# A change to a kernel

A Trainium2 kernel in raw Bass. Each change is traced through the code before it is run; then its result is given, and at the end why.

## The inputs

From the reference program:

~~~python
kernel_name = 'mk_conv_attn_hybrid_d2_conv_nhwc256_r4_ff904c'
~~~

The reference program's inputs, by name, type and shape:

~~~text
x: float32 [2, 16, 16, 64]
L0_conv_in_proj_w: float32 [64, 256]
L0_conv_conv_w: float32 [128, 128, 3, 3]
L0_conv_conv_b: float32 [128]
L0_conv_xproj_w: float32 [192, 128]
L0_conv_dt_w: float32 [4, 128, 16]
L0_conv_dt_b: float32 [4, 128]
L0_conv_A_logs: float32 [4, 128, 16]
L0_conv_Ds: float32 [4, 128]
L0_conv_out_proj_w: float32 [128, 64]
L1_attn_Wq: float32 [64, 64]
L1_attn_bq: float32 [64]
L1_attn_Wk: float32 [64, 64]
L1_attn_bk: float32 [64]
L1_attn_Wv: float32 [64, 64]
L1_attn_bv: float32 [64]
L1_ffn_router_w: float32 [8, 64]
L1_ffn_w1: float32 [8, 682, 64]
L1_ffn_w2: float32 [8, 64, 682]
L1_ffn_w3: float32 [8, 682, 64]
~~~

## The kernel

This version passes the check below. Parts that the changes do not touch are left out, as marked.

~~~python
import concourse.bass as bass
from concourse import mybir
from contextlib import ExitStack
FP32 = mybir.dt.float32
BF16 = mybir.dt.bfloat16
FP32R = mybir.dt.float32r
ALU = mybir.AluOpType
ACT = mybir.ActivationFunctionType
AX = mybir.AxisListType
B, H, W, C = 2, 16, 16, 64
L = H * W
T = B * L
P = 128
NT = T // P
D = 2 * C
N = 16
R = 16
K = 4
G = 32
E = 8
HID = 682
BODY = 4
LAG = 4
PAIRS = E // 2
STEPS = -(-2 * HID // P)
SHARED = HID // P
CUT = HID - SHARED * P
GROUPS = SHARED + 1
ORDER = [t for j in range(SHARED) for t in (j, SHARED + 1 + j)] + [SHARED]
TAPS = 9
WARM_UP = 10
REACH = 3
WIN = P + 4
NEG = -1.0e30
def hybrid_kernel(nc, x_grp, x_chan, x_tok, in_proj, conv_w, conv_b, xproj, dt_wb, a_logs, d_skip,
                  out_proj, w_qkv, w_router, w_up, w_down, out):
    ctx = ExitStack()
    with ctx:
        def sb(name, shape, dt=FP32):
            return ctx.enter_context(nc.sbuf_tensor(name, shape, dt))
        def sem(name):
            return ctx.enter_context(nc.semaphore(name))
        ps = ctx.enter_context(nc.psum_tensor("ps", [P, 8, 512], FP32))
# ... lines 44 to 52 left out
        a_log = sb("a_log", [D, K * N])
        a_exp = sb("a_exp", [D, K * N])
        a_neg = sb("a_neg", [D, K * N])
# ... lines 56 to 63 left out
        flip = sb("flip", [D, D])
# ... lines 65 to 78 left out
        bc = sb("bc", [3 * 2 * N, 2, T], BF16)
        minus = sb("minus", [3 * 2 * N, 2 * 3 * 2 * N], BF16)
        ex = sb("ex", [D, K, T])
        rd = sb("rd", [D, 3, T])
        delta = sb("delta", [D, 2, T])
        du = sb("du", [D, 2, T])
# ... lines 85 to 131 left out
        lg = [si[:, 0], si[:, 1], ysb[:], gl[:, 3]]
        gy = sb("gy", [P, NT, 2, C])
        above = {1: gy[:].rearrange("p t e c -> p (t e c)"), 2: gl[:, 1], 3: gl[:, 2]}
# ... lines 135 to 145 left out
        dve_step = sem("dve_step")
# ... lines 147 to 151 left out
        rounding_ready = sem("rounding_ready")
        above_kept = sem("above_kept")
# ... lines 154 to 157 left out
        flip_ready = sem("flip_ready")
        xi_ready, xi_padded, conv_ready, u_ready, z_done = (
            sem(n) for n in ("xi_ready", "xi_padded", "conv_ready", "u_ready", "z_done"))
        dtr_ready, dtr_kept, proj_ready, rest_ready, part_kept = (
            sem(n) for n in ("dtr_ready", "dtr_kept", "proj_ready", "rest_ready", "part_kept"))
        aexp_ready, aneg_ready, diag_ready = (sem(n) for n in ("aexp_ready", "aneg_ready", "diag_ready"))
        dt_ready, abs_ready, ex_ready, log_ready, delta_ready, du_ready = (
            sem(n) for n in ("dt_ready", "abs_ready", "ex_ready", "log_ready", "delta_ready", "du_ready"))
# ... lines 166 to 182 left out
        def tile_rows(s):
            return min(P, 2 * HID - ORDER[s] * P)
        def groups_through(S):
            return GROUPS * (S // STEPS) + S % STEPS // 2 + 1
        block = ctx.enter_context(nc.Block())
        def driven(q):
            return ps[:, BANKS_IN[q], :]
        def wait(eng, s, value):
            if isinstance(value, int) and value <= 0:
                return
            eng.wait_ge(s, value)
        def states_loop(eng, body):
            for k in range(K):
                body(k, 0)
                with eng.Fori(1, N // BODY - 1) as i:
                    body(k, i)
                body(k, N // BODY - 1)
        BANK_B, BANK_XP, BANK_C, BANK_Y = 0, 2, 4, 6
        BANKS_DT = (7, 3, 4, 6)
        BANKS_DTR = (5, 1)
        BANKS_IN = (0, 1, 3, 7)
        BANK_WARM = 4
        PRM_IN = 16 * 7
        BANK_H, BANK_O = 0, 6
        @block.sync
        def _(sp):
            sp.dma_start(xg[:], x_grp).then_inc(x_in, 16)
# ... lines 210 to 213 left out
            sp.dma_start(b_conv[:], conv_b).then_inc(prm_in, 16)
            sp.dma_start(a_log[:], a_logs).then_inc(prm_in, 16)
            sp.dma_start(dsk[:], d_skip).then_inc(prm_in, 16)
            sp.wait_ge(dt_zero, 1)
# ... lines 218 to 225 left out
            def load_raw(pair):
                for half in range(2):
                    sp.dma_start(wraw[half * C:(half + 1) * C, pair % 2],
                                 w_up[:, pair]).then_inc(raw_in[pair % 2], 16)
# ... lines 230 to 260 left out
        def _(pool):
            done = [0]
            def step(ins):
                done[0] += 1
                ins.then_inc(pool_step, 1)
            def wait_steps():
                pool.wait_ge(pool_step, done[0])
            step(nc.gpsimd.memset(sel_grp[:], 0.0))
            step(nc.gpsimd.memset(ident[:], 0.0))
# ... lines 270 to 287 left out
            step(nc.gpsimd.affine_select(out=minus[:], in_=minus[:], compare_op=ALU.is_ge, fill=0.0,
                                         base=-2 * N, pattern=[[-2 * N, 2], [0, 6 * N]], channel_multiplier=1))
            pool.wait_ge(prm_in, PRM_IN)
            for k in range(K):
                half, odd = k // 2, k % 2
# ... lines 293 to 297 left out
            step(nc.gpsimd.iota(rank[:], pattern=[[-1, E]], base=E, channel_multiplier=0,
                                allow_small_or_imprecise_dtypes=True))
            for sign in (1, -1):
                wait_steps()
                step(nc.gpsimd.affine_select(out=band[:], in_=band[:], compare_op=ALU.is_ge, fill=NEG, base=REACH,
                                             pattern=[[sign * (L - WIN - P), 2], [sign, WIN]], channel_multiplier=-sign))
            step(nc.gpsimd.memset(pr[:], 0.0))
            step(nc.gpsimd.memset(eps[:], 1e-5))
            for k in range(1, K):
                pool.wait_ge(ex_ready, k + 1)
                if k == 3:
                    pool.wait_ge(delta_ready, 1)
                nc.gpsimd.tensor_scalar(rd[:, k % 3, :], ex[:, k, :], 1.0, -1.0, ALU.add, ALU.add).then_inc(rounding_ready, 1)
                pool.wait_ge(rounding_ready, 2 * k - 1)
                nc.gpsimd.tensor_tensor(rd[:, k % 3, :], ex[:, k, :], rd[:, k % 3, :], ALU.subtract).then_inc(rounding_ready, 1)
            def prepare(k, part):
                rounding = rd[:, k % 3, :]
                if part == 0:
                    pool.wait_ge(rounding_ready, 2 * k)
                    pool.wait_ge(above_kept, len(above))
                    nc.gpsimd.tensor_tensor(rounding, above[k], rounding, ALU.add).then_inc(all_but_ln, 1)
                elif part == 1:
                    pool.wait_ge(all_but_ln, k)
                    pool.wait_ge(log_ready, k + 1)
                    nc.gpsimd.tensor_tensor(delta[:, k % 2, :], rounding, lg[k], ALU.add).then_inc(delta_ready, 1)
                elif part == 2:
                    pool.wait_ge(delta_ready, k + 1)
                    pool.wait_ge(u_ready, K)
                    nc.gpsimd.tensor_tensor(du[:, k % 2, :], delta[:, k % 2, :], u[:, k, :], ALU.mult).then_inc(du_ready, 1)
            def body(k, i):
                for q in range(BODY):
                    n = k * N + BODY * i + q
                    wait(pool, scanned, n + 1)
                    if q % 2 == 0:
                        wait(pool, c_kept, k * N // 2 + BODY // 2 * i + q // 2 + 1)
                    wait(pool, summed, n - BODY + 1)
                    nc.gpsimd.tensor_tensor(hc[:, q], hs[:, q], cs[:, q], ALU.mult).then_inc(weighted, 1)
                    if k + 1 < K and isinstance(i, int) and i == 0:
                        prepare(k + 1, q)
            states_loop(nc.gpsimd, body)
            pool.wait_ge(weighted, K * N)
            for pair in range(PAIRS):
                to = wup if pair < 2 else wnext
                pool.wait_ge(raw_in[pair % 2], 32 * (pair // 2 + 1))
                if pair == 2:
                    pool.wait_ge(y_ready, 1)
                if pair >= 2:
                    nc.gpsimd.tensor_copy(to[:, pair % 2], wraw[:, pair % 2]).then_inc(w_rounded, 1)
                pool.wait_ge(w_rounded, pair + 1)
                nc.gpsimd.tensor_tensor(to[C:2 * C, pair % 2], wraw[C:2 * C, pair % 2],
                                        to[C:2 * C, pair % 2].bitcast(FP32), ALU.subtract
                                        ).then_inc(slot_ready[pair] if pair < 2 else w_split, 1)
                if pair < 2:
                    pool.wait_ge(slot_ready[pair], 1)
                else:
                    pool.wait_ge(w_split, pair - 1)
        @block.scalar
        def _(act):
            nc.scalar.preload_act_table_set("sqrt_and_others")
            act.wait_ge(dve_step, 3)
            nc.scalar.activation(sd_g[:], mr_g[:, 1:2], ACT.Sqrt).then_inc(sd_ready, 1)
            nc.scalar.preload_act_table_set("silu_and_others")
# ... lines 360 to 365 left out
            act.wait_ge(xi_ready, 2)
            nc.scalar.activation(zs[:], ps[:, 1, :], ACT.Silu).then_inc(z_done, 1)
            act.wait_ge(prm_in, PRM_IN)
            act.wait_ge(conv_ready, 1)
            nc.scalar.activation(u[:, 0, :], ps[:, 2, :], ACT.Silu, bias=b_conv[:]).then_inc(u_ready, 1)
            def by_columns(ap, inner):
                return ap.rearrange(f"p (b {inner}) -> p b w h", b=B, h=H, w=W)
            nc.scalar.activation(by_columns(u[:, 2, :], "w h"), by_columns(ps[:, 2, :], "h w"), ACT.Silu,
                                 bias=b_conv[:]).then_inc(u_ready, 1)
            nc.scalar.preload_act_table_set("exp_and_others")
            nc.scalar.activation(a_exp[:], a_log[:], ACT.Exp).then_inc(aexp_ready, 1)
            def keep_dtr(half):
                act.wait_ge(dtr_ready, half + 1)
                nc.scalar.activation(dtr[0:2 * R, half, :], ps[0:2 * R, BANKS_DTR[half], :], ACT.Copy).then_inc(dtr_kept, 1)
            def keep_part(k, part):
                if isinstance(part, int) and part == 0:
                    act.wait_ge(proj_ready, k + 1)
                else:
                    act.wait_ge(rest_ready, 2 * k + part)
                nc.scalar.activation(bc[:, k % 2, :], ps[0:6 * N, BANK_XP if k else BANK_B, :], ACT.Copy).then_inc(part_kept, 1)
            def exp_part(k):
                act.wait_ge(abs_ready, k + 1)
                nc.scalar.activation(ex[:, k, :], ex[:, k, :], ACT.Exp, scale=-1.0).then_inc(ex_ready, 1)
            keep_dtr(0)
            keep_part(0, 0)
            keep_dtr(1)
            exp_part(0)
            keep_part(0, 1)
            for k in range(1, K):
                exp_part(k)
                if k == 2:
                    keep_part(0, 2)
            nc.scalar.preload_act_table_set("natural_log")
            for k in range(K):
                act.wait_ge(ex_ready, k + 1)
                nc.scalar.activation(lg[k], ex[:, k, :], ACT.Ln, bias=1.0).then_inc(log_ready, 1)
            act.wait_ge(u_ready, 3)
            nc.scalar.activation(by_columns(u[:, 3, :], "w h"), by_columns(ps[:, BANK_XP, :], "h w"),
                                 ACT.Copy).then_inc(u_ready, 1)
            nc.scalar.preload_act_table_set("exp_and_others")
            def body(k, i):
                if isinstance(i, int) and i == 0:
                    act.wait_ge(delta_ready, k + 1)
                for q in range(BODY):
                    n = k * N + BODY * i + q
                    wait(act, scanned, n - BODY + 1)
                    col = BODY * i + q
                    nc.scalar.activation(da[:, q, :, 1:L],
                                         delta[:, k % 2, :].rearrange("p (b l) -> p b l", b=B)[:, :, 1:L], ACT.Exp,
                                         scale=a_neg[:, bass.ds(k * N + col, 1)]).then_inc(da_ready, 1)
                    if q % 2:
                        g = k * N // 2 + BODY // 2 * i + q // 2
                        two = slice(q - 1, q + 1)
                        act.wait_ge(c_ready, g + 1)
                        wait(act, weighted, k * N + BODY * i + q - BODY + 1)
                        nc.scalar.activation(cs[:, two], ps[:, BANK_C:BANK_C + 2, :], ACT.Copy).then_inc(c_kept, 1)
                    if q == 2 and k + 1 < K and not (isinstance(i, int) and i == N // BODY - 1):
                        keep_part(k + 1, i)
            act.wait_ge(aneg_ready, 1)
            act.wait_ge(da_zero, 1)
            states_loop(nc.scalar, body)
            nc.scalar.preload_act_table_set("sqrt_and_others")
            for pair in range(2):
                act.wait_ge(raw_in[pair], 32)
                nc.scalar.activation(wup[:, pair], wraw[:, pair], ACT.Copy).then_inc(w_rounded, 1)
            act.wait_ge(var_ready, NT)
            nc.scalar.activation(sd[:], mv[:, :, 1], ACT.Sqrt, bias=eps[:]).then_inc(sdt_ready, 1)
            nc.scalar.preload_act_table_set("exp_and_others")
            act.wait_ge(tnT_ready, 2)
            nc.scalar.activation(tnT[0:C, L:T], ps[0:C, 3, 0:L], ACT.Copy).then_inc(tnT_kept, 1)
            act.wait_ge(qk_ready, 1)
            nc.scalar.activation(qT[:], ps[0:C, 0, :], ACT.Copy).then_inc(q_kept, 1)
            act.wait_ge(v_ready, 1)
            nc.scalar.activation(v[:], ps[:, 4, 0:NT * C].rearrange("p (t c) -> p t c", t=NT), ACT.Copy).then_inc(v_kept, 1)
            for t in range(NT):
                act.wait_ge(mx_ready, t // 2 + 1)
# ... lines 442 to 444 left out
            act.wait_ge(prT_ready, 2)
            nc.scalar.activation(prT[:, 2:4], ps[:, 1, :], ACT.Copy).then_inc(prT_kept_a, 1)
            nc.scalar.preload_act_table_set("sqrt_and_others")
            act.wait_ge(var_ready, 2 * NT)
            nc.scalar.activation(sd[:], mv[:, :, 1], ACT.Sqrt, bias=eps[:]).then_inc(sdt_ready, 1)
            nc.scalar.preload_act_table_set("exp_and_others")
            act.wait_ge(fT_ready, 1)
            nc.scalar.activation(fT[:], ps[0:C, 2, :], ACT.Copy).then_inc(fT_kept, 1)
            act.wait_ge(lsub_ready, 1)
            nc.scalar.activation(le[:], lo[:], ACT.Exp).then_inc(le_ready, 1)
            nc.scalar.preload_act_table_set("silu_and_others")
            def keep_pair(pair):
                act.wait_ge(down_done, GROUPS * (pair + 1))
                wait(act, yT_ready, pair)
                nc.scalar.activation(ysb[:], ps[:, BANK_O + pair % 2, :], ACT.Copy).then_inc(y_kept, 1)
            for pair in range(PAIRS):
                for s in range(STEPS):
                    S = STEPS * pair + s
# ... lines 463 to 471 left out
        def _(dve):
            done = [0]
            def chain(ins):
                done[0] += 1
                ins.then_inc(dve_step, 1)
                dve.wait_ge(dve_step, done[0])
            nc.vector.memset(gl[:, 0, 0:T // 2], 0.0).then_inc(warm_set, 1)
            nc.vector.memset(w_dt[0:2 * R], 0.0).then_inc(dt_zero, 1)
# ... lines 480 to 498 left out
            dve.wait_ge(prm_in, PRM_IN)
            dve.wait_ge(pool_step, 8)
            for half in range(K // 2):
                chain(nc.vector.tensor_scalar(d_cross[:, half, :], ident[:], dsk[:, 2 * half:2 * half + 1], None, ALU.mult))
                nc.vector.scalar_tensor_tensor(d_cross[:, half, :], flip[:], dsk[:, 2 * half + 1:2 * half + 2],
                                               d_cross[:, half, :], ALU.mult, ALU.add).then_inc(diag_ready, 1)
            dve.wait_ge(aexp_ready, 1)
            nc.vector.tensor_scalar(a_neg[:], a_exp[:], -1.0, None, ALU.mult).then_inc(aneg_ready, 1)
            def step(ins):
                done[0] += 1
                ins.then_inc(dve_step, 1)
                return done[0]
            def prepare_first():
                rounding = rd[:, 0, :]
                dve.wait_ge(ex_ready, 1)
                chain(nc.vector.tensor_scalar(rounding, ex[:, 0, :], 1.0, -1.0, ALU.add, ALU.add))
                chain(nc.vector.tensor_tensor(rounding, ex[:, 0, :], rounding, ALU.subtract))
                mark = step(nc.vector.scalar_tensor_tensor(rounding, ps[:, BANKS_DT[0], :], 0.0, rounding, ALU.max, ALU.add))
                keep_above(2)
                dve.wait_ge(flip_ready, 1)
                nc.vector.tensor_copy(u[:, 1, :], ps[:, BANK_XP, :]).then_inc(u_ready, 1)
                dve.wait_ge(dve_step, mark)
                dve.wait_ge(log_ready, 1)
                nc.vector.tensor_tensor(delta[:, 0, :], rounding, lg[0], ALU.add).then_inc(delta_ready, 1)
                dve.wait_ge(delta_ready, 1)
                dve.wait_ge(u_ready, 1)
                nc.vector.tensor_tensor(du[:, 0, :], delta[:, 0, :], u[:, 0, :], ALU.mult).then_inc(du_ready, 1)
            def body(k, i):
                if isinstance(i, int) and i == 0:
                    dve.wait_ge(du_ready, k + 1)
                def times_b(q):
                    n = k * N + BODY * i + q
                    dve.wait_ge(b_ready, n + 1)
                    nc.vector.tensor_tensor(driven(q), driven(q), du[:, k % 2, :], ALU.mult).then_inc(b_used, 1)
                def scan(q):
                    n = k * N + BODY * i + q
                    dve.wait_ge(da_ready, n + 1)
                    dve.wait_ge(b_used, n + 1)
                    wait(dve, weighted, n - BODY + 1)
                    nc.vector.tensor_tensor_scan(hs[:, q, :], da[:, q].rearrange("p b l -> p (b l)"),
                                                 driven(q), 0.0, ALU.mult, ALU.add).then_inc(scanned, 1)
                times_b(0)
                for q in range(1, BODY):
                    times_b(q)
                    scan(q - 1)
                scan(BODY - 1)
            for k in range(K):
                dve.wait_ge(dt_ready, k + 1)
                nc.vector.tensor_scalar(ex[:, k, :].bitcast(mybir.dt.int32),
                                        ps[:, BANKS_DT[k], :].bitcast(mybir.dt.int32), 0x7FFFFFFF, None,
                                        ALU.bitwise_and).then_inc(abs_ready, 1)
            def keep_above(k):
                nc.vector.tensor_scalar(above[k], ps[:, BANKS_DT[k], :], 0.0, None, ALU.max).then_inc(above_kept, 1)
            keep_above(3)
            prepare_first()
            keep_above(1)
            states_loop(nc.vector, body)
            dve.wait_ge(y_ready, 1)
            dve.wait_ge(z_done, 1)
            for b in range(B):
                one = slice(b * L, (b + 1) * L)
                nc.vector.tensor_tensor(yg[:, one], ps[:, BANK_Y, one], zs[:, one], ALU.mult).then_inc(yg_ready, 1)
            dve.wait_ge(op_ready, 1)
            dve.wait_ge(xt_in, 16)
            def over(ap, n):
                return ap.unsqueeze(2).broadcast_to([P, NT, n])
            def layer_norm(src, turn):
                for t in range(NT):
                    last = step(nc.vector.bn_stats(st[:, t, :], src[:, t, :]))
                dve.wait_ge(dve_step, last)
                for t in range(NT):
                    aggregated = nc.vector.bn_aggr(mv[:, t, :], st[:, t, :])
# ... lines 571 to 592 left out
            for b in range(B):
# ... lines 594 to 597 left out
                chain(nc.vector.tensor_reduce(mx[:, two], sc[:, two, :], AX.X, ALU.max))
                nc.vector.tensor_scalar(nm[:, two], mx[:, two], -(C ** -0.5), None, ALU.mult).then_inc(mx_ready, 1)
            dve.wait_ge(prT_ready, 1)
            nc.vector.tensor_copy(prT[:, 0:2], ps[:, 0, :].rearrange("p (t k q) -> p t k q", t=2, k=2)).then_inc(prT_kept_d, 1)
# ... lines 602 to 612 left out
            dve.wait_ge(f_split, 1)
            nc.vector.tensor_tensor(fl[:], ps[:, 2, :], fh[:].bitcast(FP32), ALU.subtract).then_inc(f_split, 1)
            dve.wait_ge(lo_ready, NT)
            lps = ps[:, 7, 0:NT * E].rearrange("p (t e) -> p t e", t=NT)
            chain(nc.vector.tensor_reduce(g1[:], lps, AX.X, ALU.max))
            nc.vector.tensor_tensor(lo[:], lps, over(g1[:], E), ALU.subtract).then_inc(lsub_ready, 1)
            ranks = rank[:].unsqueeze(1).broadcast_to([P, NT, E])
            def softmax():
                dve.wait_ge(le_ready, 1)
                chain(nc.vector.tensor_reduce(g2[:], le[:], AX.X, ALU.add))
                chain(nc.vector.reciprocal(g3[:], g2[:]))
                chain(nc.vector.tensor_tensor(pb[:], le[:], over(g3[:], E), ALU.mult))
            def largest(src, top):
                chain(nc.vector.tensor_reduce(top[:], src[:], AX.X, ALU.max))
                chain(nc.vector.tensor_tensor(key[:], src[:], over(top[:], E), ALU.is_equal))
                chain(nc.vector.tensor_tensor(key[:], key[:], ranks, ALU.mult))
            def lowest_index(one_hot):
                chain(nc.vector.tensor_reduce(g1[:], key[:], AX.X, ALU.max))
                chain(nc.vector.tensor_tensor(one_hot[:], key[:], over(g1[:], E), ALU.is_equal))
            def renorm():
                chain(nc.vector.tensor_tensor(g2[:], m1[:], m2[:], ALU.add))
                chain(nc.vector.tensor_scalar(g2[:], g2[:], 1e-9, None, ALU.add))
                chain(nc.vector.reciprocal(g3[:], g2[:]))
# ... lines 636 to 653 left out
            def add_pair(pair):
                dve.wait_ge(yT_ready, pair + 1)
                g_ap = gate[:, :, 2 * pair:2 * pair + 2].unsqueeze(3).broadcast_to([P, NT, 2, C])
                nc.vector.tensor_tensor(gy[:], ps[:, BANK_O + pair % 2, :].rearrange("p (t e c) -> p t e c", t=NT, e=2),
                                        g_ap, ALU.mult).then_inc(y_added, 1)
                dve.wait_ge(y_added, 2 * pair + 1)
                if pair < PAIRS - 1:
                    nc.vector.tensor_tensor(acc[:], acc[:], gy[:], ALU.add).then_inc(y_added, 1)
                    dve.wait_ge(y_added, 2 * pair + 2)
            dve.wait_ge(acc_set, 2)
            for pair in range(PAIRS):
                for s in range(STEPS):
                    S = STEPS * pair + s
# ... lines 667 to 670 left out
                    nc.vector.tensor_tensor(gl[0:rows, S % 4, :], ps[0:rows, BANK_H + 2 * (S % 3) + 1, :],
                                            si[0:rows, S % 2, :], ALU.mult).then_inc(glu_ready, 1)
                    if pair == 0:
                        gate_step(s)
# ... lines 675 to 678 left out
            chain(nc.vector.tensor_tensor(t2[:], gy[:, :, 0, :], gy[:, :, 1, :], ALU.add))
            nc.vector.tensor_tensor(res[:], t1[:], t2[:], ALU.add).then_inc(res_ready, 1)
        @block.tensor
        def _(pe):
            def keep_warm(count, bank=BANK_WARM):
                for _ in range(count):
                    nc.tensor.matmul(ps[:, bank, :], warm[:, 0:P], warm[:], start=True, stop=True)
# ... lines 686 to 696 left out
            for half in range(2):
                nc.tensor.matmul(ps[:, half, :], w_in[:, half * D:(half + 1) * D], xn[:], start=True,
                                 stop=True).then_inc(xi_ready, 1)
            pe.wait_ge(xi_padded, B)
            pe.wait_ge(conv_in, 16)
# ... lines 702 to 705 left out
            last.then_inc(conv_ready, 1)
            def dt_rows(half):
                nc.tensor.matmul(ps[0:2 * R, BANKS_DTR[half], :], w_xp[:, half, 0:2 * R], u[:, 2 * half, :], start=True,
                                 stop=True).then_inc(dtr_ready, 1)
            def project(k):
                nc.tensor.matmul(ps[0:6 * N, BANK_XP if k else BANK_B, :], w_rep[:, k, :], u[:, 2 * (k // 2), :], start=True,
                                 stop=True).then_inc(proj_ready, 1)
            def take_off(k, part):
                pe.wait_ge(part_kept, 3 * k + part)
                nc.tensor.matmul(ps[0:6 * N, BANK_XP if k else BANK_B, :], minus[:, bass.ds(6 * N * part - 6 * N, 6 * N)],
                                 bc[:, k % 2, :], start=False, stop=True, skip_group_check=True).then_inc(rest_ready, 1)
            def dt_product(k):
                nc.tensor.matmul(ps[:, BANKS_DT[k], :], w_dt[:, k, :], dtr[:, k // 2, :], start=True,
                                 stop=True).then_inc(dt_ready, 1)
            def skip(half):
                nc.tensor.matmul(ps[:, BANK_Y, :], d_cross[:, half, :], u[:, 2 * half, :], start=(half == 0), stop=False)
            def sum_state(q, n):
                wait(pe, weighted, n + 1)
                last_state = isinstance(n, int) and n == K * N - 1
                nc.tensor.matmul(ps[:, BANK_Y, :], ident[:], hc[:, q % BODY, :], start=False,
                                 stop=last_state).then_inc(y_ready if last_state else summed, 1)
            def body(k, i):
                peeled = i if isinstance(i, int) else None
                if peeled == 0:
                    pe.wait_ge(part_kept, 3 * (k + 1))
                for q in range(BODY):
                    n = k * N + BODY * i + q
                    if k == 0 and peeled == 0 and q == 2:
                        pe.wait_ge(above_kept, len(above))
                    wait(pe, scanned, n - BODY + 1)
                    nc.tensor.matmul(driven(q),
                                     sel_row[:, bass.ds(BODY * i + q, 1)].broadcast_to([6 * N, D]),
                                     bc[:, k % 2, :], start=True, stop=True).then_inc(b_ready, 1)
                    if q % 2 == 0:
                        wait(pe, c_kept, k * N // 2 + BODY // 2 * i + q // 2)
                        for p in (q, q + 1):
                            last = nc.tensor.matmul(ps[:, BANK_C + p % 2, :],
                                                    sel_row[:, bass.ds(N + BODY * i + p, 1)].broadcast_to([6 * N, D]),
                                                    bc[:, k % 2, :], start=True, stop=True)
                        last.then_inc(c_ready, 1)
                    if not (isinstance(n, int) and n < LAG):
                        sum_state(q - LAG, n - LAG)
                    if q == 1 and k + 1 < K:
                        if peeled == 0:
                            if k == 0:
                                pe.wait_ge(delta_ready, 1)
                                keep_warm(5, BANKS_DT[0])
                                pe.wait_ge(u_ready, K)
                            project(k + 1)
                        elif peeled is None:
                            take_off(k + 1, i)
            pe.wait_ge(u_ready, 1)
            pe.wait_ge(prm_in, PRM_IN)
            dt_rows(0)
            pe.wait_ge(pool_step, 13 + 6 * K)
            project(0)
            pe.wait_ge(u_ready, 2)
            pe.wait_ge(z_done, 1)
            dt_rows(1)
            pe.wait_ge(dtr_kept, 1)
            pe.wait_ge(dtr_set, 1)
            pe.wait_ge(mrc_copied, 1)
            dt_product(0)
            dt_product(1)
            pe.wait_ge(dtr_kept, 2)
            dt_product(2)
            take_off(0, 1)
            dt_product(3)
            take_off(0, 2)
            pe.wait_ge(diag_ready, K // 2)
            nc.tensor.matmul(ps[:, BANK_XP, :], flip[:], u[:, 0, :], start=True, stop=True).then_inc(flip_ready, 1)
            pe.wait_ge(above_kept, 1)
            skip(0)
            skip(1)
            pe.wait_ge(above_kept, 2)
            states_loop(nc.tensor, body)
            for n in range(K * N - LAG, K * N):
                sum_state(n, n)
            keep_warm(3)
            pe.wait_ge(out_in, 16)
            for t in range(NT):
                pe.wait_ge(yg_ready, t // 2 + 1)
                last = nc.tensor.matmul(ps[:, 0, t * C:(t + 1) * C], yg[:, t * P:(t + 1) * P], w_out[:], start=True, stop=True)
            last.then_inc(op_ready, 1)
            keep_warm(12)
# ... lines 791 to 799 left out
            for j in range(2):
                nc.tensor.matmul(ps[0:C, 2 * j, :], wqkv[:, j, :], tnT[:], start=True, stop=True).then_inc(qk_ready, 1)
            for t in range(NT):
                last = nc.tensor.matmul(ps[:, 4, t * C:(t + 1) * C], tnT[:, t * P:(t + 1) * P], wqkv[:, 2, :], start=True, stop=True)
# ... lines 804 to 837 left out
            for t in range(NT):
                nc.tensor.matmul(ps[:, 7, t * E:(t + 1) * E], fT[0:C, t * P:(t + 1) * P], w_rt[:], start=True,
                                 stop=True).then_inc(lo_ready, 1)
            def ups(pair, s):
                S = STEPS * pair + s
# ... lines 843 to 866 left out
            def turn_pair(pair):
                pe.wait_ge(y_kept, pair + 1)
                for t in range(NT):
                    last = nc.tensor.transpose(ps[:, BANK_O + pair % 2, t * P:(t + 1) * P], ysb[:, t * P:(t + 1) * P],
                                               ident[:])
                last.then_inc(yT_ready, 1)
# ... lines 873 to 885 left out
def kernel(**inputs):
# ... lines 887 to 913 left out
    for name, a in laid.items():
        a = _np.ascontiguousarray(a)
        arrays[f"{name}_dram"] = a
        args.append(nc.dram_tensor(f"{name}_dram", a.shape, _mybir.dt.from_np(a.dtype), kind="ExternalInput").ap())
    args.append(nc.dram_tensor("out_dram", (P, NT, C), _mybir.dt.float32, kind="ExternalOutput").ap())
# ... lines 919 to 922 left out
~~~

## The check

Each version is built for the chip and then run in the instruction-level simulator with its race detector on. The run must end, and the outputs must be finite and agree with the reference within bounds. A version can fail by a data race, a semaphore race, a deadlock, NaN or inf, wrong values, a read of memory that it has not written, or a refusal by the build. The simulator fills memory that was never written with NaN and refuses most reads of bytes that still belong to an earlier tile.

## Change 1, to the kernel above

~~~diff
--- before.py
+++ after.py
@@ -191,16 +191,20 @@
             if isinstance(value, int) and value <= 0:
                 return
             eng.wait_ge(s, value)
-        def states_loop(eng, body):
+        def states_loop(eng, body, written_out=()):
             for k in range(K):
                 body(k, 0)
-                with eng.Fori(1, N // BODY - 1) as i:
-                    body(k, i)
+                if k in written_out:
+                    for i in range(1, N // BODY - 1):
+                        body(k, i)
+                else:
+                    with eng.Fori(1, N // BODY - 1) as i:
+                        body(k, i)
                 body(k, N // BODY - 1)
         BANK_B, BANK_XP, BANK_C, BANK_Y = 0, 2, 4, 6
-        BANKS_DT = (7, 3, 4, 6)
-        BANKS_DTR = (5, 1)
-        BANKS_IN = (0, 1, 3, 7)
+        BANKS_DT = (7, 3, 2, 2)
+        BANKS_DTR = (5, 2)
+        BANKS_IN = (0, 1, 7, 3)
         BANK_WARM = 4
         PRM_IN = 16 * 7
         BANK_H, BANK_O = 0, 6
@@ -303,18 +307,21 @@
                                              pattern=[[sign * (L - WIN - P), 2], [sign, WIN]], channel_multiplier=-sign))
             step(nc.gpsimd.memset(pr[:], 0.0))
             step(nc.gpsimd.memset(eps[:], 1e-5))
-            for k in range(1, K):
-                pool.wait_ge(ex_ready, k + 1)
-                if k == 3:
-                    pool.wait_ge(delta_ready, 1)
-                nc.gpsimd.tensor_scalar(rd[:, k % 3, :], ex[:, k, :], 1.0, -1.0, ALU.add, ALU.add).then_inc(rounding_ready, 1)
-                pool.wait_ge(rounding_ready, 2 * k - 1)
-                nc.gpsimd.tensor_tensor(rd[:, k % 3, :], ex[:, k, :], rd[:, k % 3, :], ALU.subtract).then_inc(rounding_ready, 1)
+            def rounding_of(k, part):
+                rounding = rd[:, k % 3, :]
+                if part == 0:
+                    pool.wait_ge(ex_ready, k + 1)
+                    if k == 3:
+                        pool.wait_ge(delta_ready, 1)
+                    nc.gpsimd.tensor_scalar(rounding, ex[:, k, :], 1.0, -1.0, ALU.add, ALU.add).then_inc(rounding_ready, 1)
+                else:
+                    pool.wait_ge(rounding_ready, 2 * k - 1)
+                    nc.gpsimd.tensor_tensor(rounding, ex[:, k, :], rounding, ALU.subtract).then_inc(rounding_ready, 1)
             def prepare(k, part):
                 rounding = rd[:, k % 3, :]
                 if part == 0:
                     pool.wait_ge(rounding_ready, 2 * k)
-                    pool.wait_ge(above_kept, len(above))
+                    pool.wait_ge(above_kept, k)
                     nc.gpsimd.tensor_tensor(rounding, above[k], rounding, ALU.add).then_inc(all_but_ln, 1)
                 elif part == 1:
                     pool.wait_ge(all_but_ln, k)
@@ -322,7 +329,7 @@
                     nc.gpsimd.tensor_tensor(delta[:, k % 2, :], rounding, lg[k], ALU.add).then_inc(delta_ready, 1)
                 elif part == 2:
                     pool.wait_ge(delta_ready, k + 1)
-                    pool.wait_ge(u_ready, K)
+                    pool.wait_ge(u_ready, (3, 2, 4)[k - 1])
                     nc.gpsimd.tensor_tensor(du[:, k % 2, :], delta[:, k % 2, :], u[:, k, :], ALU.mult).then_inc(du_ready, 1)
             def body(k, i):
                 for q in range(BODY):
@@ -332,9 +339,38 @@
                         wait(pool, c_kept, k * N // 2 + BODY // 2 * i + q // 2 + 1)
                     wait(pool, summed, n - BODY + 1)
                     nc.gpsimd.tensor_tensor(hc[:, q], hs[:, q], cs[:, q], ALU.mult).then_inc(weighted, 1)
-                    if k + 1 < K and isinstance(i, int) and i == 0:
-                        prepare(k + 1, q)
-            states_loop(nc.gpsimd, body)
+                    if k == 0:
+                        if n == 3:
+                            prepare(1, 0)
+                        elif n == 5:
+                            prepare(1, 1)
+                        elif n == 12:
+                            prepare(1, 2)
+                        elif n == 13:
+                            rounding_of(2, 0)
+                        elif n == 15:
+                            rounding_of(2, 1)
+                    elif k == 1:
+                        if n == N + 1:
+                            rounding_of(3, 0)
+                        elif n == N + 3:
+                            rounding_of(3, 1)
+                        elif n == N + 5:
+                            prepare(2, 0)
+                        elif n == N + 8:
+                            prepare(2, 1)
+                        elif n == N + 10:
+                            prepare(2, 2)
+                    elif k == 2:
+                        if n == 2 * N + 1:
+                            prepare(3, 0)
+                        elif n == 2 * N + 3:
+                            prepare(3, 1)
+                        elif n == 2 * N + 6:
+                            prepare(3, 2)
+            rounding_of(1, 0)
+            rounding_of(1, 1)
+            states_loop(nc.gpsimd, body, (0, 1, 2))
             pool.wait_ge(weighted, K * N)
             for pair in range(PAIRS):
                 to = wup if pair < 2 else wnext
@@ -372,36 +408,38 @@
                 return ap.rearrange(f"p (b {inner}) -> p b w h", b=B, h=H, w=W)
             nc.scalar.activation(by_columns(u[:, 2, :], "w h"), by_columns(ps[:, 2, :], "h w"), ACT.Silu,
                                  bias=b_conv[:]).then_inc(u_ready, 1)
-            nc.scalar.preload_act_table_set("exp_and_others")
-            nc.scalar.activation(a_exp[:], a_log[:], ACT.Exp).then_inc(aexp_ready, 1)
             def keep_dtr(half):
                 act.wait_ge(dtr_ready, half + 1)
                 nc.scalar.activation(dtr[0:2 * R, half, :], ps[0:2 * R, BANKS_DTR[half], :], ACT.Copy).then_inc(dtr_kept, 1)
             def keep_part(k, part):
-                if isinstance(part, int) and part == 0:
+                if part == 0:
                     act.wait_ge(proj_ready, k + 1)
                 else:
                     act.wait_ge(rest_ready, 2 * k + part)
-                nc.scalar.activation(bc[:, k % 2, :], ps[0:6 * N, BANK_XP if k else BANK_B, :], ACT.Copy).then_inc(part_kept, 1)
+                nc.scalar.activation(bc[:, k % 2, :], ps[0:6 * N, BANK_XP, :], ACT.Copy).then_inc(part_kept, 1)
+            def magnitude(k):
+                act.wait_ge(dt_ready, k + 1)
+                nc.scalar.activation(ex[:, k, :], ps[:, BANKS_DT[k], :], ACT.Abs).then_inc(abs_ready, 1)
+            def keep_above(k):
+                act.wait_ge(dt_ready, k + 1)
+                nc.scalar.activation(above[k], ps[:, BANKS_DT[k], :], ACT.Relu).then_inc(above_kept, 1)
             def exp_part(k):
                 act.wait_ge(abs_ready, k + 1)
                 nc.scalar.activation(ex[:, k, :], ex[:, k, :], ACT.Exp, scale=-1.0).then_inc(ex_ready, 1)
-            keep_dtr(0)
-            keep_part(0, 0)
-            keep_dtr(1)
-            exp_part(0)
-            keep_part(0, 1)
-            for k in range(1, K):
-                exp_part(k)
-                if k == 2:
-                    keep_part(0, 2)
-            nc.scalar.preload_act_table_set("natural_log")
-            for k in range(K):
+            def log_part(k):
                 act.wait_ge(ex_ready, k + 1)
                 nc.scalar.activation(lg[k], ex[:, k, :], ACT.Ln, bias=1.0).then_inc(log_ready, 1)
-            act.wait_ge(u_ready, 3)
-            nc.scalar.activation(by_columns(u[:, 3, :], "w h"), by_columns(ps[:, BANK_XP, :], "h w"),
-                                 ACT.Copy).then_inc(u_ready, 1)
+            def keep_flipped(k):
+                act.wait_ge(flip_ready, (k + 1) // 2)
+                nc.scalar.activation(u[:, k, :], ps[:, BANK_XP, :], ACT.Copy).then_inc(u_ready, 1)
+            keep_dtr(0)
+            nc.scalar.preload_act_table_set("exp_and_others")
+            nc.scalar.activation(a_exp[:], a_log[:], ACT.Exp).then_inc(aexp_ready, 1)
+            exp_part(0)
+            exp_part(1)
+            nc.scalar.preload_act_table_set("natural_log")
+            log_part(0)
+            log_part(1)
             nc.scalar.preload_act_table_set("exp_and_others")
             def body(k, i):
                 if isinstance(i, int) and i == 0:
@@ -413,17 +451,49 @@
                     nc.scalar.activation(da[:, q, :, 1:L],
                                          delta[:, k % 2, :].rearrange("p (b l) -> p b l", b=B)[:, :, 1:L], ACT.Exp,
                                          scale=a_neg[:, bass.ds(k * N + col, 1)]).then_inc(da_ready, 1)
+                    if k == 0 and n == 1:
+                        keep_above(1)
                     if q % 2:
                         g = k * N // 2 + BODY // 2 * i + q // 2
                         two = slice(q - 1, q + 1)
                         act.wait_ge(c_ready, g + 1)
                         wait(act, weighted, k * N + BODY * i + q - BODY + 1)
                         nc.scalar.activation(cs[:, two], ps[:, BANK_C:BANK_C + 2, :], ACT.Copy).then_inc(c_kept, 1)
-                    if q == 2 and k + 1 < K and not (isinstance(i, int) and i == N // BODY - 1):
-                        keep_part(k + 1, i)
+                    if k == 0:
+                        if n == 2:
+                            keep_dtr(1)
+                        elif n == 5:
+                            magnitude(2)
+                        elif n == 6:
+                            keep_above(2)
+                        elif n == 8:
+                            magnitude(3)
+                        elif n == 9:
+                            keep_above(3)
+                        elif n == 10:
+                            exp_part(2)
+                        elif n == 11:
+                            keep_flipped(1)
+                        elif n == 12:
+                            exp_part(3)
+                        elif n >= 13:
+                            keep_part(1, n - 13)
+                    elif k == 1:
+                        if n == N + 6:
+                            nc.scalar.preload_act_table_set("natural_log")
+                            log_part(2)
+                            log_part(3)
+                            nc.scalar.preload_act_table_set("exp_and_others")
+                        elif n in (N + 3, N + 10, N + 13):
+                            keep_part(2, (N + 3, N + 10, N + 13).index(n))
+                    elif k == 2:
+                        if n == 2 * N + 2:
+                            keep_flipped(3)
+                        elif n in (2 * N + 6, 2 * N + 9, 2 * N + 12):
+                            keep_part(3, (2 * N + 6, 2 * N + 9, 2 * N + 12).index(n))
             act.wait_ge(aneg_ready, 1)
             act.wait_ge(da_zero, 1)
-            states_loop(nc.scalar, body)
+            states_loop(nc.scalar, body, (0, 1, 2))
             nc.scalar.preload_act_table_set("sqrt_and_others")
             for pair in range(2):
                 act.wait_ge(raw_in[pair], 32)
@@ -502,27 +572,10 @@
                 chain(nc.vector.tensor_scalar(d_cross[:, half, :], ident[:], dsk[:, 2 * half:2 * half + 1], None, ALU.mult))
                 nc.vector.scalar_tensor_tensor(d_cross[:, half, :], flip[:], dsk[:, 2 * half + 1:2 * half + 2],
                                                d_cross[:, half, :], ALU.mult, ALU.add).then_inc(diag_ready, 1)
-            dve.wait_ge(aexp_ready, 1)
-            nc.vector.tensor_scalar(a_neg[:], a_exp[:], -1.0, None, ALU.mult).then_inc(aneg_ready, 1)
             def step(ins):
                 done[0] += 1
                 ins.then_inc(dve_step, 1)
                 return done[0]
-            def prepare_first():
-                rounding = rd[:, 0, :]
-                dve.wait_ge(ex_ready, 1)
-                chain(nc.vector.tensor_scalar(rounding, ex[:, 0, :], 1.0, -1.0, ALU.add, ALU.add))
-                chain(nc.vector.tensor_tensor(rounding, ex[:, 0, :], rounding, ALU.subtract))
-                mark = step(nc.vector.scalar_tensor_tensor(rounding, ps[:, BANKS_DT[0], :], 0.0, rounding, ALU.max, ALU.add))
-                keep_above(2)
-                dve.wait_ge(flip_ready, 1)
-                nc.vector.tensor_copy(u[:, 1, :], ps[:, BANK_XP, :]).then_inc(u_ready, 1)
-                dve.wait_ge(dve_step, mark)
-                dve.wait_ge(log_ready, 1)
-                nc.vector.tensor_tensor(delta[:, 0, :], rounding, lg[0], ALU.add).then_inc(delta_ready, 1)
-                dve.wait_ge(delta_ready, 1)
-                dve.wait_ge(u_ready, 1)
-                nc.vector.tensor_tensor(du[:, 0, :], delta[:, 0, :], u[:, 0, :], ALU.mult).then_inc(du_ready, 1)
             def body(k, i):
                 if isinstance(i, int) and i == 0:
                     dve.wait_ge(du_ready, k + 1)
@@ -542,16 +595,35 @@
                     times_b(q)
                     scan(q - 1)
                 scan(BODY - 1)
-            for k in range(K):
+            def keep_first_part(part):
+                if part == 0:
+                    dve.wait_ge(proj_ready, 1)
+                else:
+                    dve.wait_ge(rest_ready, part)
+                nc.vector.tensor_copy(bc[:, 0, :], ps[0:6 * N, BANK_B, :]).then_inc(part_kept, 1)
+            def magnitude(k):
                 dve.wait_ge(dt_ready, k + 1)
                 nc.vector.tensor_scalar(ex[:, k, :].bitcast(mybir.dt.int32),
                                         ps[:, BANKS_DT[k], :].bitcast(mybir.dt.int32), 0x7FFFFFFF, None,
                                         ALU.bitwise_and).then_inc(abs_ready, 1)
-            def keep_above(k):
-                nc.vector.tensor_scalar(above[k], ps[:, BANKS_DT[k], :], 0.0, None, ALU.max).then_inc(above_kept, 1)
-            keep_above(3)
-            prepare_first()
-            keep_above(1)
+            keep_first_part(0)
+            magnitude(0)
+            magnitude(1)
+            dve.wait_ge(aexp_ready, 1)
+            nc.vector.tensor_scalar(a_neg[:], a_exp[:], -1.0, None, ALU.mult).then_inc(aneg_ready, 1)
+            keep_first_part(1)
+            rounding = rd[:, 0, :]
+            dve.wait_ge(ex_ready, 1)
+            chain(nc.vector.tensor_scalar(rounding, ex[:, 0, :], 1.0, -1.0, ALU.add, ALU.add))
+            chain(nc.vector.tensor_tensor(rounding, ex[:, 0, :], rounding, ALU.subtract))
+            mark = step(nc.vector.scalar_tensor_tensor(rounding, ps[:, BANKS_DT[0], :], 0.0, rounding, ALU.max, ALU.add))
+            keep_first_part(2)
+            dve.wait_ge(dve_step, mark)
+            dve.wait_ge(log_ready, 1)
+            nc.vector.tensor_tensor(delta[:, 0, :], rounding, lg[0], ALU.add).then_inc(delta_ready, 1)
+            dve.wait_ge(delta_ready, 1)
+            dve.wait_ge(u_ready, 1)
+            nc.vector.tensor_tensor(du[:, 0, :], delta[:, 0, :], u[:, 0, :], ALU.mult).then_inc(du_ready, 1)
             states_loop(nc.vector, body)
             dve.wait_ge(y_ready, 1)
             dve.wait_ge(z_done, 1)
@@ -730,8 +802,11 @@
                     pe.wait_ge(part_kept, 3 * (k + 1))
                 for q in range(BODY):
                     n = k * N + BODY * i + q
-                    if k == 0 and peeled == 0 and q == 2:
-                        pe.wait_ge(above_kept, len(above))
+                    if k == 0 and n == 2:
+                        pe.wait_ge(delta_ready, 1)
+                        keep_warm(5, BANKS_DT[0])
+                    elif k == 0 and n == 3:
+                        pe.wait_ge(above_kept, 1)
                     wait(pe, scanned, n - BODY + 1)
                     nc.tensor.matmul(driven(q),
                                      sel_row[:, bass.ds(BODY * i + q, 1)].broadcast_to([6 * N, D]),
@@ -745,40 +820,55 @@
                         last.then_inc(c_ready, 1)
                     if not (isinstance(n, int) and n < LAG):
                         sum_state(q - LAG, n - LAG)
-                    if q == 1 and k + 1 < K:
-                        if peeled == 0:
-                            if k == 0:
-                                pe.wait_ge(delta_ready, 1)
-                                keep_warm(5, BANKS_DT[0])
-                                pe.wait_ge(u_ready, K)
-                            project(k + 1)
-                        elif peeled is None:
-                            take_off(k + 1, i)
+                    if k == 0:
+                        if n == 3:
+                            pe.wait_ge(dtr_kept, 2)
+                            dt_product(2)
+                        elif n == 7:
+                            pe.wait_ge(above_kept, 2)
+                            dt_product(3)
+                        elif n == 10:
+                            pe.wait_ge(above_kept, 3)
+                            flip_channels(0)
+                        elif n == 12:
+                            pe.wait_ge(u_ready, 3)
+                            project(1)
+                        elif n > 12 and n < 15:
+                            take_off(1, n - 12)
+                    elif k == 1:
+                        if n == N + 2:
+                            project(2)
+                        elif n in (N + 5, N + 11):
+                            take_off(2, (N + 5, N + 11).index(n) + 1)
+                    elif k == 2:
+                        if n == 2 * N + 1:
+                            flip_channels(1)
+                        elif n == 2 * N + 4:
+                            pe.wait_ge(u_ready, K)
+                            project(3)
+                        elif n in (2 * N + 7, 2 * N + 10):
+                            take_off(3, (2 * N + 7, 2 * N + 10).index(n) + 1)
+            def flip_channels(half):
+                nc.tensor.matmul(ps[:, BANK_XP, :], flip[:], u[:, 2 * half, :], start=True, stop=True).then_inc(flip_ready, 1)
             pe.wait_ge(u_ready, 1)
             pe.wait_ge(prm_in, PRM_IN)
             dt_rows(0)
             pe.wait_ge(pool_step, 13 + 6 * K)
             project(0)
-            pe.wait_ge(u_ready, 2)
-            pe.wait_ge(z_done, 1)
-            dt_rows(1)
             pe.wait_ge(dtr_kept, 1)
             pe.wait_ge(dtr_set, 1)
             pe.wait_ge(mrc_copied, 1)
             dt_product(0)
             dt_product(1)
-            pe.wait_ge(dtr_kept, 2)
-            dt_product(2)
             take_off(0, 1)
-            dt_product(3)
+            pe.wait_ge(u_ready, 2)
+            pe.wait_ge(z_done, 1)
+            dt_rows(1)
             take_off(0, 2)
             pe.wait_ge(diag_ready, K // 2)
-            nc.tensor.matmul(ps[:, BANK_XP, :], flip[:], u[:, 0, :], start=True, stop=True).then_inc(flip_ready, 1)
-            pe.wait_ge(above_kept, 1)
             skip(0)
             skip(1)
-            pe.wait_ge(above_kept, 2)
-            states_loop(nc.tensor, body)
+            states_loop(nc.tensor, body, (0, 1, 2))
             for n in range(K * N - LAG, K * N):
                 sum_state(n, n)
             keep_warm(3)
~~~

### Trace

1. Hunks, in order.
- `states_loop` gains `written_out`; with N=16 and BODY=4 the middle trips are i=1,2, as Python ints or under `Fori(1, 3)`.
- `BANKS_DT` becomes (7,3,2,2), `BANKS_DTR` (5,2), `BANKS_IN` (0,1,7,3).
- Pool: `rounding_of` is split out; `prepare(k,...)` is scheduled by n; the `above_kept` and `u_ready` waits change.
- ACT: `magnitude`, `keep_above`, `keep_flipped` are added; only exps and logs 0 and 1 stay before the loop, and the rest go by n.
- DVE: `keep_first_part` (bc slot 0) is added, magnitudes 0 and 1 stay, and `prepare_first` is inlined.
- PE: dt_product(2,3), flips, projections and take_offs move inside the body; `flip_ready` reaches 2.

2. Python side. `flip_channels` is defined after `body` but before `states_loop` runs, so the name resolves. For k=3 the tests short-circuit on `k == 0`, `k == 1`, `k == 2`, so no register n is compared. In k=0,1,2 every i on Pool, ACT and PE is an int. DVE keeps Fori; its body has no n test.

3. Is there a cycle before the loop? PE: dt_rows(0) to bank 5, project(0) to bank 0, `dtr_kept` 1. ACT does keep_dtr(0) after u0 and u2, with no DVE wait between. PE then runs dt_product(0), dt_product(1), and take_off(0,1) waits `part_kept` 1. DVE's `keep_first_part(0)` needs only `proj_ready` 1. DVE then has dt_ready 1 and 2, and aexp_ready, which ACT gives after keep_dtr(0). `keep_first_part(1)` needs rest_ready 1. PE dt_rows(1) follows u_ready 2 and z_done, then take_off(0,2) on part_kept 2. DVE needs ex_ready 1, rest_ready 2, log_ready 1, all delivered. No cycle.

4. Bank 2 before the loop: dt_rows(1) overwrites conv output. Both silu reads precede u_ready 2, which PE waits. Skips in bank 6 use u0 and u2, covered by that wait; dt_product(3) no longer occupies bank 6. Whether an omitted earlier reader of bank 6 remains cannot be seen; the old code wrote that bank there too.

5. First trips, k=0. n=0 writes bank 0 after part_kept 3, DVE's third read. n=1 writes bank 1 after z_done. n=2 writes bank 7 after `delta_ready` 1, which follows DVE's max-add on that bank. n=3 writes bank 3: are both readers finished? DVE magnitude(1) precedes abs_ready 2, which ACT waited in exp_part(1); ACT's keep_above(1) gives `above_kept` 1, which PE waits. Closed, and the two readers are mutually ordered as well.
ACT issues keep_above(1) at n=1 before its c_ready 1 wait, so PE at n=3 does get released. C banks 4 and 5: keep_dtr(0) read bank 5 before dtr_kept 1.

6. Bank 2 in k=0, event by event.
- PE n=3: dtr_kept 2 (ACT n=2, needing nothing from PE n=3), then dt_product(2).
- ACT n=5 magnitude(2), n=6 keep_above(2). PE n=7 waits above_kept 2, then dt_product(3). ACT da(6) needs scanned 3, available from PE n≤2.
- ACT n=8 magnitude(3), n=9 keep_above(3); PE n=10 waits 3, then flip 0. PE n=10's c_kept 5 is ACT n=9's own copy, before keep_above(3), not after PE.
- ACT n=11 keep_flipped(1) on flip_ready 1; it first needs c_ready 6, incremented at PE n=10 before the flip. u_ready 3.
- PE n=12 waits u_ready 3, project(1). ACT n=13 needs c_ready 7, issued earlier in PE n=12, then proj_ready 2.
- PE n=13 part_kept 4; ACT n=14 rest_ready 3; PE n=14 part_kept 5 (its c_kept 7 is ACT n=13); ACT n=15 rest_ready 4, part_kept 6. body(1,0) waits 6.
No cycle and no unordered bank access.

7. Accumulation bits: the Trainium skill's PSUM page says first_mm clears a bank's bits over its quadrants. Is there a `start=True` in bank 2 between a projection and its take_offs? k=0: none between n=12 and 14. k=1: project at N+2, take_offs at N+5 and N+11, none. k=2: the flip is at 2N+1, before project(3) at 2N+4. For k=0's own projection bank 0 is untouched until n=0.

8. k=1. project(2) overwrites bank 2 after part_kept 6. ACT N+3: proj_ready 3; it overwrites bc slot 0, last read by PE n=15, earlier in PE's queue. PE N+5: part_kept 7; ACT N+10: rest_ready 5; PE N+11: 8; ACT N+13: rest_ready 6, part_kept 9. Matches `3 * (k + 1)`.
k=2: flip 1 after part_kept 9; ACT 2N+2 waits `(3+1)//2` = 2; u_ready 4; PE 2N+4 waits 4. Parts at 2N+6, 9, 12 reach 12, with rest_ready 7 and 8.

9. Pool. n=3: rounding_ready 2 and above_kept 1. n=5: log_ready 2, given before ACT's loop. n=12: u_ready 3 from ACT n=11, which needs weighted 8 only. n=13: ex_ready 3 (ACT n=10). N+1: ex_ready 4 (ACT n=12); rd slot 0 is free after delta_ready 1. N+5: rounding_ready 4, above_kept 2. N+8: log_ready 3 (ACT N+6, needing scanned N+3).
Does N+8 overwrite delta slot 0 under ACT? Pool waited scanned N+9; each scan waited its da_ready, so k=0 decays are done. du slot 0 at N+10: scanned N+11 implies all k=0 b_used. k=2 repeats this with slot 1, log_ready 4, u_ready 4.

10. Semaphores with two incrementers: part_kept (DVE 3, then ACT), abs_ready (DVE 2, then ACT), delta_ready (DVE, then Pool). ACT's fourth part_kept follows proj_ready 2, which PE issues after waiting 3. ACT magnitude(2) follows its own wait of abs_ready 2. Pool's delta increment follows scanned 6. u_ready is now ACT alone: u0, u2, u1, u3, so the waits (3,2,4) pick the right slots.

11. Values: u2 is stored column-ordered, so flip times u2 equals the old transposed copy of flipped u0. ACT Abs and Relu run under the exp set; the skill's ScalarE page lists both there. Logs 2 and 3 at N+6 sit between their table loads. Relu equals max with 0. ACT and DVE may read PSUM, and bc is SBUF, so its bf16 write is legal.

12. Weighing: the omitted sp lines and later phases keep their totals (log 4, above 3, abs 4, u 4). The riskiest access is bank 2, shared by dt rows, two dt products, flips and projections; `pe.wait_ge(above_kept, 3)` and `pe.wait_ge(u_ready, 3)` are among the waits that close it. No fault was found; the forecast is a pass.

Verdict before the run: it passes the check (chance of passing: 88 in 100).

### Result

The version passed the check. It also gave the right result on a Trainium2 chip.

## Why change 1 passed

A near version deadlocked:

~~~text
DeadlockException: Deadlock detected!
simulate(): machine quiescent with 46 timeline(s) still parked — deadlock:
  core 0 I-1299: parked on SemWait { wait: SyncWait { sync_type: semaphore, id: 160, ant_name: Some("weighted"), wait_mode: sem_ge_reg, wait_value: None, wait_reg: Some("DVE_tmp_1296") }, receive_overhead_ns: 7 }
  core 0 I-2013: parked on SemWait { wait: SyncWait { sync_type: semaphore, id: 160, ant_name: Some("weighted"), wait_mode: sem_ge_imm, wait_value: Some(40), wait_reg: None }, receive_overhead_ns: 29 }
  core 0 I-354: parked on SemWait { wait: SyncWait { sync_type: semaphore, id: 138, ant_name: Some("u_ready"), wait_mode: sem_ge_i
~~~

From that version to this one:

~~~diff
--- before.py
+++ after.py
@@ -330,5 +330,5 @@
                 elif part == 2:
                     pool.wait_ge(delta_ready, k + 1)
-                    pool.wait_ge(u_ready, k + 2 - (k == 2))
+                    pool.wait_ge(u_ready, (3, 2, 4)[k - 1])
                     nc.gpsimd.tensor_tensor(du[:, k % 2, :], delta[:, k % 2, :], u[:, k, :], ALU.mult).then_inc(du_ready, 1)
             def body(k, i):
~~~

The easiest break is Pool's wait in `prepare(k, 2)`, on a counter whose order is not the order of k. The ACT queue alone raises `u_ready`, in the order u0, u2, u1, u3, so it ends at 4. `pool.wait_ge(u_ready, (3, 2, 4)[k - 1])` gives u1, u2 and u3 the counts 3, 2 and 4, all reachable.

The near version's `k + 2 - (k == 2)` gives 3, 3, 5. The 3 for k=2 is merely later than needed. The 5 exceeds the total, so Pool stops for ever in `prepare(3, 2)` at n = 2N+6 = 38.

That trip's product is issued before the wait, so `weighted` can reach 39. The message's wait for 40 is thus one short, as ACT's copy at n = 43 or PE's `sum_state(q - LAG, n - LAG)` at that trip would need. The register wait is likely DVE's scan, and I-354 likely Pool; the message cuts off its value. The deciding rule, a wait above the total of all increments never ends, comes from the code's counts.

Bank 2 is shared safely because `u_ready` 2, `dtr_kept` 2, `above_kept` 2 and 3, `u_ready` 3, `part_kept` 6 and 9 and `u_ready` 4, in that order, release it between uses.

The trace in hindsight. Step 10 decided it, with step 8: the order u0, u2, u1, u3 is matched to the waits (3, 2, 4), and the total of 4 appears in step 12. Step 9 is false where it says ACT n=11 "needs weighted 8 only": besides `weighted` 8, that trip waits for `scanned` 8, `c_ready` 6 and `flip_ready` 1, as step 6 partly lists; none depends on Pool's n=12, so the conclusion stands. Step 6 is false where it says that scanned 3 is "available from PE n≤2": DVE issues `times_b(3)` before `scan(2)`, so it also needs PE's `b_ready` at n=3; that matmul waits only for `above_kept` 1 from ACT n=1, so no cycle arises. Step 10's list of semaphores with two incrementers leaves out, among others, `du_ready` (DVE, then Pool after scanned 13) and the unchanged `w_rounded` (ACT, then Pool); both of these are ordered. Step 1 is loose where it says that projections and take_offs "move inside the body": those for k=1 to 3 were already there and are only rescheduled. The other recounted figures hold, among them part_kept 6, 9 and 12 and rest_ready up to 8. Step 4 left an omitted reader of bank 6 open; the simulator pass settles that for the checker, and the right chip result shows only that this run was correct.

To carry over. When producers of a counted semaphore are reordered, list its increments in issue order and check each consumer's wait against both the position it needs and the total, since a formula fitted to some indices can overshoot at the last one.
